# A change to a kernel

A Trainium2 kernel in raw Bass for eight cores. Each change is traced through the code before it is run; then its result is given, and at the end why.

## The inputs

From the reference program:

~~~python
kernel_name = 'mk_sandwich_d1_jaxref_1024_8fa582'
~~~

The reference program's inputs, by name, type and shape, before any split over the cores:

~~~text
L0_attn_x: float32 [8, 4096, 1024]
L0_ffn_slot_init: float32 [64, 1024]
L0_ffn_w1: float32 [2048, 512]
L0_ffn_b1: float32 [512]
L0_ffn_w2: float32 [512, 64]
L0_ffn_b2: float32 [64]
L0_ffn_tau: float32 [1]
L0_ffn_Wih: float32 [3072, 1024]
L0_ffn_Whh: float32 [3072, 1024]
L0_ffn_bih: float32 [3072]
L0_ffn_bhh: float32 [3072]
L0_ffn_wq: float32 [1024, 256]
L0_ffn_bq: float32 [256]
L0_ffn_wk: float32 [1024, 256]
L0_ffn_bk: float32 [256]
L0_ffn_wv: float32 [1024, 1024]
L0_ffn_bv: float32 [1024]
L0_ffn_ln_g: float32 [1024]
L0_ffn_ln_b: float32 [1024]
L0_ffn_wvp: float32 [1024, 1024]
L0_ffn_bvp: float32 [1024]
L0_ffn_wo: float32 [1024, 1024]
L0_ffn_bo: float32 [1024]
~~~

## The kernel

This version passes the check below. Parts that the changes do not touch are left out, as marked.

~~~python
import numpy as np
import ml_dtypes
import concourse.bass as bass
import concourse.mybir as mybir
from concourse.bass_utils import run_bass_kernel_spmd
from contextlib import ExitStack
F32 = mybir.dt.float32
BF16 = mybir.dt.bfloat16
AF = mybir.ActivationFunctionType
OP = mybir.AluOpType
AX = mybir.AxisListType.X
P = 128
NT = 32
NP = NT // 2
D = 1024
H = 512
NS = 64
DQ = 256
EPS = 1e-5
ROOT_EPS = EPS ** 0.5
NCORES = 8
NX1 = 5
NPAIRED = 12
NX3 = 8
GC = 4
NW = 3
NSP = 4
NMID = 3
NCHUNK = 52
NG = NCHUNK // GC
ROWS = ("bhr", "bhz", "bhn", "bir", "biz", "bin", "bv", "bvp", "g", "b", "bo")
NROW = 2 * len(ROWS)
SELECT = {"r": ("bhr", "bir"), "z": ("bhz", "biz"), "hn": ("bhn",), "in": ("bin",), "bv": ("bv",),
          "bvp": ("bvp",), "g": ("g",), "b": ("b",), "bo0": 0, "bo1": 1}
NSEL = len(SELECT)
def _build():
    nc = bass.Bass("TRN2", target_bir_lowering=False, dynamic_dma_scratch_size=4096)
    def din(name, shp, dt=F32):
        return nc.dram_tensor(name, shp, dt, kind="ExternalInput").ap()
    x_d = din("x", [NT * P, D])
    out_d = nc.dram_tensor("out", [NT * P, D], F32, kind="ExternalOutput").ap()
    w1a_d = din("w1a", [GC, P, D])
    w1b_d = din("w1b", [GC, P, D])
    w2_d = din("w2", [P, 4 * NS])
    b1_d = din("b1", [H])
    b2_d = din("b2", [NS])
    tau_d = din("tau", [1])
    st_d = din("slotT", [P, 8 * NS])
    spk_d = din("slotP", [P, H])
    whh_d = din("whh", [3, 2, GC, P, D])
    wmid_d = din("wmid", [NG, GC, P, D])
    x2_d = nc.dram_tensor("x2", [2 * NSP * P, D], F32, kind="Internal").ap()
    rows_d = din("rows", [NROW, H])
    bqk_d = din("bqk", [P, 4])
    cmat_d = din("c_mat", [P, 4 * P], BF16)
    ce2_d = din("c_e2", [P, NT])
    cps_d = din("c_ps", [P, P])
    csel_d = din("c_sel", [NS, NSEL * P], BF16)
    x_r = x_d.rearrange("(j p) c -> p j c", p=P)
    out_r = out_d.rearrange("(j p) c -> p j c", p=P)
    x2_r = x2_d.rearrange("(j p) c -> p j c", p=P)
    def row(ap, n, parts):
        return ap.rearrange("(o j) -> o j", o=1).broadcast_to((parts, n))
    es = ExitStack()
    with es:
        sbt = lambda name, shp, dt=F32: es.enter_context(nc.sbuf_tensor(name, shp, dt))
        sem = lambda name: es.enter_context(nc.semaphore(name))
# ... lines 68 to 83 left out
        nb = sbt("nb", [P, NT])
        tmp = sbt("tmp", [P, 8])
        smT = sbt("smT", [P, 8], BF16)
        smf = sbt("smf", [P, 8])
        crow = sbt("crow", [P, H], BF16)
        brow = sbt("brow", [NS, H], BF16)
        csel = sbt("csel", [NS, NSEL * P], BF16)
        tau = sbt("tau_s", [P, 1])
        itau = sbt("itau", [P, 1])
        dnr = mv[:, 0:1]
        bn6 = sbt("bn6", [P, 24])
        bqk = sbt("bqk_s", [P, 4])
        wsl = sbt("wsl", [P, NW * GC * D], BF16)
        x1b = sbt("x1b", [P, NX1 * D], BF16)
        tri, upr, one, eye = (cmat[:, k * P:(k + 1) * P] for k in range(4))
        R0 = es.enter_context(nc.psum_tensor("R0", [P, D], F32))
        R1 = es.enter_context(nc.psum_tensor("R1", [P, D], F32))
        R2 = es.enter_context(nc.psum_tensor("R2", [P, D], F32))
        R3 = es.enter_context(nc.psum_tensor("R3", [P, D], F32))
        RR = [R0, R1, R2, R3]
        SI = R2[:, 0:H]
        XB = R2[:, H:D].bitcast(BF16)
        BA = R3[:, 0:H]
        BB = R3[:, H:D]
        SPARE = R0[:, H:D]
        DN = R1[:, 0:1]
        ea = ExitStack()
        sba = lambda name, shp, dt=F32: ea.enter_context(nc.sbuf_tensor(name, shp, dt))
# ... lines 112 to 117 left out
        eb = db
# ... lines 119 to 128 left out
        sbm = lambda name, shp, dt=F32: em.enter_context(nc.sbuf_tensor(name, shp, dt))
        msl = sbm("msl", [P, NMID * GC * D], BF16)
        spk = x1b[:, 4 * D:5 * D].bitcast(F32)
        c_ps = sbm("cps", [P, P])
        aT = sbm("aT", [P, NP * P], BF16)
        siT = sbm("siT", [P, H], BF16)
        svd = sbm("svd", [P, D], BF16)
        snb = svd[:, 0:H]
        snT = svd[:, H:D]
        vb = siT
        svT = x1b[:, 4 * D:5 * D]
        svf = wsl[:, 8 * D:10 * D].bitcast(F32)
        qd = sbm("qd", [P, 2 * P], BF16)
        kTs = sbm("kTs", [P, 2 * NS], BF16)
        ebd = sbm("ebd", [P, P], BF16)
        ebT = sbm("ebT", [P, P], BF16)
        sm = sbm("smx", [P, 16])
        st3 = sbm("st3", [P, 4])
        em.close()
        pr = gh[:, 0:H]
        pz = gh[:, H:D]
        hn = gh[:, D:D + H]
        yv = pr
        def xs(j):
            return sb_x[:, j * D:(j + 1) * D]
        def x1s(j):
            return x1b[:, (j % NX1) * D:(j % NX1 + 1) * D]
        def x3s(j):
            return x3b[:, (j % NX3) * D:(j % NX3 + 1) * D]
        def pair(p):
            return sb_x[:, 2 * p * D:2 * (p + 1) * D]
        def slot(g):
            if NW <= g < NW + NSP:
                return pair(g - NW).bitcast(BF16)
            ten, k = ((wsl, g) if g < NW else (x1b, 0) if g == 7 else (msl, g - 8) if g < 11 else (wsl, g - 11))
            return ten[:, k * GC * D:(k + 1) * GC * D]
        def wch(c):
            return slot(c // GC)[:, (c % GC) * D:(c % GC + 1) * D]
        xTv = xT[:].rearrange("p (u c t k) -> p u c t k", u=2, t=2, k=P)
        s_xin = {a: sem(f"xin{a}") for a in (0, 1, *range(2, NT, 2))}
        s_wm = [sem(f"wm{g}") for g in range(NG)]
# ... lines 170 to 173 left out
        (s_st, s_w1a, s_w1b, s_w2, s_cmat, s_e2, s_tau, s_b1, s_b2, s_sel, s_bqk, s_spk, s_ps, s_out) = (
            sem(f"d_{n}") for n in ("st", "w1a", "w1b", "w2", "cmat", "e2", "tau", "b1", "b2", "sel", "bqk",
                                    "spk", "ps", "out"))
        s_set, s_r1, s_s2, s_r3, s_x3 = (sem(n) for n in ("set", "r1", "s2", "r3", "x3"))
        s_x1 = [sem("x1even"), sem("x1odd")]
        s_bn, s_agg, s_var, s_x2, s_xT = (sem(n) for n in ("bn", "agg", "var", "x2", "xT"))
        s_log, s_top, s_low, s_dist, s_wgt, s_al = (sem(n) for n in ("log", "top", "low", "dist", "wgt", "al"))
        s_smT, s_bhi, s_brow, s_itau, s_csum, s_crow = (
            sem(n) for n in ("smT", "bhi", "brow", "itau", "csum", "crow"))
        s_cum, s_tr, s_hA, s_hB, s_lg, s_si, s_gate, s_c0 = (
            sem(n) for n in ("cum", "tr", "hA", "hB", "lg", "si", "gate", "c0"))
        s_sqc, s_sqx, s_gA, s_gB, s_exp, s_gh = (
            sem(n) for n in ("sqc", "sqx", "gA", "gB", "exp", "gh"))
        (s_dn, s_siT0, s_pr, s_pz, s_pn, s_alT, s_snT0, s_qk, s_sc, s_pv, s_ebT0, s_sco, s_gb, s_psm, s_yT0, s_pvp, s_svT0,
         s_po) = (sem("m_" + n) for n in ("dn", "siT0", "pr", "pz", "pn", "alT", "snT0", "qk", "sc", "pv", "ebT0", "sco",
                                          "gb", "psm", "yT0", "pvp", "svT0", "po"))
        (s_siT, s_ebd0, s_gates, s_snT, s_qk1, s_soft, s_norm, s_yT, s_svT, s_mean, s_svd0) = (
            sem("m_" + n) for n in ("siT", "ebd0", "gates", "snT", "qk1", "soft", "norm", "yT", "svT", "mean", "svd0"))
        (s_tr_r, s_tr_z, s_tr_n, s_aT, s_eb, s_vb, s_svb, s_svT1, s_svf, s_svd1, s_yrs) = (
            sem("m_" + n) for n in ("tanh_r", "tanh_z", "tanh_n", "aT", "eb", "vb", "svb", "svT1", "svf", "svd1",
                                    "yrs"))
        s_tp, s_tq, s_tv, s_ts, s_tf = (sem("t_" + n) for n in ("prod", "sqr", "var", "scale", "sum"))
        def group(j):
            return j // 2 if j < NPAIRED else NPAIRED // 2 + (j - NPAIRED) // 4
        def group_size(j):
            return (2 if j % 2 else 0) if j < NPAIRED else (4 if j % 4 == 3 else 0)
        def xin(j):
            return s_xin[j if j < 2 else j - j % 2]
        FIRST, LAST = -4, NP + 6
        SPILL_AT = {4: 0, 5: 1, 6: 2, 7: 3}
        LOAD_AT = {8: (2,), 10: (0, 1), 11: (3,), 12: (4,), 13: (5,), 14: (6,)}
        GATE_AT = {5: 0, 7: 1, 9: 2}
        turns = list(range(2 * NSP, NT)) + list(range(2 * NSP))
        def by4(ap):
            return ap.rearrange("p (t s) -> p t s", s=NS)
        def sp_program(s):
            def load_x(a, n):
                s.dma_start(out=sb_x[:, a * D:(a + n) * D].rearrange("p (j c) -> p j c", c=D),
                            in_=x_r[:, a:a + n, :]).then_inc(s_xin[a], 16)
# ... lines 213 to 222 left out
            for i in range(FIRST, LAST):
                if i == NP:
                    s.dma_start(out=bqk[:], in_=bqk_d).then_inc(s_bqk, 16)
                    s.wait_ge(s_cum, NT)
                    s.dma_start(out=spk, in_=spk_d).then_inc(s_spk, 16)
# ... lines 228 to 239 left out
            s.wait_ge(s_sqx, NT)
            s.dma_start(out=c_ps[:], in_=cps_d).then_inc(s_ps, 16)
            for p in range(NSP):
                s.wait_ge(s_spill[p], 16)
                if p == 0:
                    s.wait_ge(s_pz, 2)
                elif p < 3:
                    s.wait_ge(s_pn, p)
                else:
                    s.wait_ge(s_qk, 1)
                s.wait_ge(s_wm[12], 16)
                s.dma_start(out=pair(p).rearrange("p (j c) -> p j c", c=D),
                            in_=x2_r[:, 2 * p:2 * p + 2, :]).then_inc(s_back[p], 16)
# ... lines 253 to 256 left out
        def pool_program(g):
            def load(name_sem, out, in_):
                g.dma_start(out=out, in_=in_).then_inc(name_sem, 16)
            def load_group(name_sem, out, in_):
                load(name_sem, out.rearrange("p (k c) -> p k c", c=D), in_.rearrange("k p c -> p k c"))
            def load_whh(n):
                for u in range(2):
                    load_group(s_whh[n][u], whh_at[n][:, u * GC * D:(u + 1) * GC * D], whh_d[n, u])
            def stats_pow(j):
                n = group_size(j)
                if n:
                    a = j - n + 1
                    g.wait_ge(s_var, group(j) + 1)
                    g.tensor_tensor(r1[:, a:j + 1], r1[:, a:j + 1], half[:, 0:n], op=OP.pow).then_inc(s_r1, 1)
            def make_x1(j):
                if not 0 <= j < NT:
                    return
                if j % (2 if j < NPAIRED else 4) == 0:
                    g.wait_ge(s_r1, group(j) + 1)
                if j >= NX1:
                    g.wait_ge(s_cum, j - NX1 + 3)
                g.tensor_scalar(x1s(j), xs(j), nm[:, j:j + 1], r1[:, j:j + 1],
                                op0=OP.add, op1=OP.mult).then_inc(s_x1[j % 2], 1)
            def scale2(j):
                if not 0 <= j < NT:
                    return
                g.wait_ge(s_sqc, j + 1)
                g.tensor_tensor(s2[:, j:j + 1], s2[:, j:j + 1], half[:, 0:1], op=OP.pow).then_inc(s_s2, 1)
            def make_x3(j):
# ... lines 286 to 296 left out
                g.tensor_scalar(x3s(j), xs(j), nm[:, j:j + 1], r3[:, j:j + 1],
                                op0=OP.add, op1=OP.mult).then_inc(s_x3, 1)
            load(s_st, sT[:], st_d)
            g.memset(rowf, 0.0).then_inc(s_set, 1)
# ... lines 301 to 338 left out
            g.wait_ge(s_hA, NP)
            load_group(s_wm[8], slot(8), wmid_d[8])
            g.wait_ge(s_lg, NP)
            load_group(s_wm[9], slot(9), wmid_d[9])
            g.wait_ge(s_si, NT)
            load_group(s_wm[10], slot(10), wmid_d[10])
            for n in (11, 12):
                g.wait_ge(s_pr, n - 10)
                load_group(s_wm[n], slot(n), wmid_d[n])
            g.wait_ge(s_norm, 8)
            g.tensor_tensor(sm[:, 10:11], sm[:, 9:10], half[:, 0:1], op=OP.pow).then_inc(s_yrs, 1)
            for u, j in enumerate(turns):
                g.wait_ge(s_tq, u + 1)
                g.tensor_scalar(s2[:, j:j + 1], sq[:, j:j + 1], EPS, 1.0, op0=OP.add, op1=OP.mult).then_inc(s_tv, 1)
                g.wait_ge(s_tv, u + 1)
                g.tensor_tensor(s2[:, j:j + 1], s2[:, j:j + 1], half[:, 0:1], op=OP.pow).then_inc(s_ts, 1)
        def dve_program(v):
            def stats(j):
                b = bn6[:, (j % 2) * 12:(j % 2) * 12 + 12]
# ... lines 358 to 363 left out
                if n:
# ... lines 365 to 368 left out
                    v.tensor_scalar(nb[:, a:j + 1], mvp[:, :, 0], -1.0 / 32.0, ROOT_EPS / 32.0,
                                    op0=OP.mult, op1=OP.add)
                    v.tensor_scalar(r1[:, a:j + 1], mvp[:, :, 1], EPS, None, op0=OP.add).then_inc(s_var, 1)
            def make_x2(j):
                if not 0 <= j < NT:
                    return
                v.wait_ge(s_s2, j + 1)
                v.scalar_tensor_tensor(xs(j), RR[j % 2][:], s2[:, j:j + 1], xs(j),
                                       op0=OP.mult, op1=OP.add).then_inc(s_x2, 1)
            def evac_t(j):
                if not 0 <= j < NT:
                    return
                v.wait_ge(s_tr, j + 1)
                v.tensor_copy(xTv[:, j // 2 % 2, :, j % 2, :],
                              XB.rearrange("p (c k) -> p c k", k=P)).then_inc(s_xT, 1)
            def top(i):
                if not 0 <= i < NP:
# ... lines 386 to 396 left out
                for t2 in range(2):
                    v.wait_ge(s_top, 2 * i + t2 + 1)
                    v.tensor_scalar(db[:, o + t2 * NS:o + (t2 + 1) * NS], lg[:, t2 * NS:(t2 + 1) * NS],
                                    m8[:, 8 * t2 + 7:8 * t2 + 8], -1e30, op0=OP.is_lt, op1=OP.mult).then_inc(s_low, 1)
                for t2 in range(2):
                    v.wait_ge(s_low, 2 * i + t2 + 1)
# ... lines 403 to 405 left out
            def weigh(i):
                if not (0 <= i < NP and i % 2):
                    return
                k = i // 2
                v.wait_ge(s_exp, k + 1)
                v.tensor_reduce(zb[:], by4(eb[:]), axis=AX, op=OP.add).then_inc(s_wgt, 1)
                v.wait_ge(s_wgt, 2 * k + 1)
                v.reciprocal(rz[:], zb[:]).then_inc(s_wgt, 1)
                v.wait_ge(s_wgt, 2 * k + 2)
                v.tensor_tensor(by4(alpha[:, 4 * k * NS:4 * (k + 1) * NS]), by4(eb[:]),
                                rz[:].unsqueeze(2).broadcast_to((P, 4, NS)), op=OP.mult).then_inc(s_al, 1)
            def slot_mean():
                v.wait_ge(s_st, 16)
                v.tensor_reduce(smf[:], by4(sT[:]), axis=AX, op=OP.add).then_inc(s_smT, 1)
                v.wait_ge(s_smT, 1)
                v.tensor_scalar(smT[:], smf[:], 1.0 / NS, None, op0=OP.mult).then_inc(s_smT, 1)
            def bias_rows():
                v.wait_ge(s_set, 4)
                v.wait_ge(s_rows[0], 16)
                v.wait_ge(s_rows[1], 16)
                v.tensor_copy(brow[0:32, :], rowf[0:32, :]).then_inc(s_brow, 1)
                v.tensor_copy(htb[32:64, H:D], rowf[32:64, :]).then_inc(s_bhi, 1)
                v.wait_ge(s_bhi, 1)
                v.tensor_tensor(brow[32:64, :], rowf[32:64, :], htb[32:64, H:D],
                                op=OP.subtract).then_inc(s_brow, 1)
            def tau_row():
                v.wait_ge(s_tau, 16)
                v.tensor_reduce(tmp[:, 0:1], tau[:], axis=AX, op=OP.max,
                                apply_absolute_value=True).then_inc(s_itau, 1)
                v.wait_ge(s_itau, 1)
                v.tensor_scalar(tmp[:, 1:2], tmp[:, 0:1], 0.1, None, op0=OP.add).then_inc(s_itau, 1)
                v.wait_ge(s_itau, 2)
                v.reciprocal(itau[:], tmp[:, 1:2]).then_inc(s_itau, 1)
            def const_row():
                v.wait_ge(s_c0, 1)
                v.wait_ge(s_b1, 16)
                v.tensor_tensor(b1r, SI[0:NS, :], b1r, op=OP.add).then_inc(s_csum, 1)
                v.wait_ge(s_csum, 1)
                v.tensor_copy(crow[0:1, :], b1r[0:1, :]).then_inc(s_crow, 1)
                v.tensor_copy(htb[32:33, 0:H], b1r[32:33, :]).then_inc(s_csum, 1)
                v.wait_ge(s_csum, 2)
                v.tensor_tensor(crow[32:33, :], b1r[32:33, :], htb[32:33, 0:H],
                                op=OP.subtract).then_inc(s_crow, 1)
            for i in range(FIRST, LAST):
# ... lines 450 to 474 left out
                make_x2(2 * i + 1)
            v.wait_ge(s_dn, 2)
            v.tensor_scalar(dnr, DN, 1e-8, None, op0=OP.add).then_inc(s_siT, 1)
            v.wait_ge(s_siT, 1)
            v.reciprocal(dnr, dnr).then_inc(s_siT, 1)
            v.wait_ge(s_siT, 2)
            v.wait_ge(s_si, NT)
            v.wait_ge(s_sqx, NT)
            v.tensor_scalar(snb, SI, dnr, None, op0=OP.mult).then_inc(s_siT, 1)
            def turned(dst, dup=1):
                xv = XB[:, 0:4 * P].rearrange("p (k h s) -> p k h s", h=2, s=NS)
                return dst.rearrange("p (h k u s) -> p k h u s", h=2, k=4, u=dup)[:, :, :, 0, :], xv
            v.memset(ebd[:], 0.0).then_inc(s_ebd0, 1)
            v.wait_ge(s_siT0, 1)
            v.tensor_copy(*turned(siT[:])).then_inc(s_siT, 1)
            v.wait_ge(s_pr, 2)
            v.wait_ge(s_gh, 3)
            v.tensor_tensor(pr, BA, pr, op=OP.add).then_inc(s_gates, 1)
            v.wait_ge(s_tr_r, 1)
            v.scalar_tensor_tensor(hn, pr, 1.0, hn, op0=OP.add, op1=OP.mult).then_inc(s_gates, 1)
            v.wait_ge(s_pz, 2)
            v.tensor_tensor(pz, BB, pz, op=OP.add).then_inc(s_gates, 1)
            v.wait_ge(s_pn, 2)
            v.wait_ge(s_gates, 2)
            v.scalar_tensor_tensor(hn, hn, 0.5, R0[:, 0:H], op0=OP.mult, op1=OP.add).then_inc(s_gates, 1)
            v.wait_ge(s_tr_z, 1)
            v.tensor_scalar(pr, pz, -0.5, 0.5, op0=OP.mult, op1=OP.add).then_inc(s_gates, 1)
            v.wait_ge(s_spk, 16)
            v.scalar_tensor_tensor(spk, pz, 1.0, spk, op0=OP.add, op1=OP.mult).then_inc(s_gates, 1)
            v.wait_ge(s_tr_n, 1)
            v.wait_ge(s_gates, 5)
            v.tensor_tensor(hn, hn, pr, op=OP.mult).then_inc(s_gates, 1)
            v.wait_ge(s_gates, 7)
            v.scalar_tensor_tensor(snb, spk, 0.5, hn, op0=OP.mult, op1=OP.add).then_inc(s_gates, 1)
            v.wait_ge(s_gates, 8)
            v.scalar_tensor_tensor(hn, spk, 0.5, hn, op0=OP.mult, op1=OP.add).then_inc(s_gates, 1)
            v.wait_ge(s_snT0, 1)
            v.tensor_copy(*turned(snT)).then_inc(s_snT, 1)
            v.wait_ge(s_qk, 1)
            v.wait_ge(s_bqk, 16)
            for k in range(2):
                v.tensor_scalar(qd[:, k * P:(k + 1) * P].rearrange("p (u s) -> p u s", s=NS),
                                R0[:, k * NS:(k + 1) * NS].unsqueeze(1).broadcast_to((P, 2, NS)), bqk[:, k:k + 1],
                                1.0 / 16.0, op0=OP.add, op1=OP.mult).then_inc(s_qk1, 1)
                v.tensor_scalar(kTs[:, k * NS:(k + 1) * NS], R0[:, (2 + k) * NS:(3 + k) * NS], bqk[:, 2 + k:3 + k],
                                None, op0=OP.add).then_inc(s_qk1, 1)
            v.wait_ge(s_sc, 1)
            v.tensor_reduce(sm[:, 0:1], R1[:, H:H + NS], axis=AX, op=OP.max).then_inc(s_soft, 1)
            v.wait_ge(s_soft, 1)
            v.tensor_scalar(sm[:, 1:2], sm[:, 0:1], -1.0, None, op0=OP.mult).then_inc(s_soft, 1)
            v.wait_ge(s_eb, 2)
            v.reciprocal(sm[:, 3:4], sm[:, 2:3]).then_inc(s_soft, 1)
            v.wait_ge(s_ebT0, 1)
            v.tensor_copy(ebT[:], XB[:, 0:P]).then_inc(s_soft, 1)
            v.wait_ge(s_sco, 1)
            v.wait_ge(s_soft, 3)
            v.wait_ge(s_gates, 9)
            v.scalar_tensor_tensor(yv, BB, sm[:, 3:4], hn, op0=OP.mult, op1=OP.add).then_inc(s_norm, 1)
            v.wait_ge(s_norm, 1)
            v.bn_stats(bn6[:, 0:6], yv).then_inc(s_norm, 1)
            v.wait_ge(s_norm, 2)
            v.bn_aggr(st3[:, 0:2], bn6[:, 0:6]).then_inc(s_norm, 1)
            v.wait_ge(s_norm, 3)
            v.tensor_tensor(st3[:, 2:3], st3[:, 0:1], st3[:, 0:1], op=OP.mult).then_inc(s_norm, 1)
            v.wait_ge(s_psm, 1)
            v.tensor_copy(sm[:, 4:7], R1[:, H:H + 3]).then_inc(s_norm, 1)
            v.wait_ge(s_norm, 5)
            v.tensor_scalar(sm[:, 7:8], sm[:, 4:5], -1.0, None, op0=OP.mult).then_inc(s_norm, 1)
            v.wait_ge(s_norm, 6)
            v.scalar_tensor_tensor(sm[:, 8:9], sm[:, 4:5], sm[:, 7:8], sm[:, 6:7],
                                   op0=OP.mult, op1=OP.add).then_inc(s_norm, 1)
            v.wait_ge(s_norm, 7)
            v.scalar_tensor_tensor(sm[:, 9:10], sm[:, 5:6], EPS, sm[:, 8:9],
                                   op0=OP.add, op1=OP.add).then_inc(s_norm, 1)
            v.wait_ge(s_gb, 2)
            v.scalar_tensor_tensor(yv, yv, sm[:, 7:8], SI, op0=OP.add, op1=OP.mult).then_inc(s_norm, 1)
            v.wait_ge(s_norm, 9)
            v.wait_ge(s_yrs, 1)
            v.scalar_tensor_tensor(snb, yv, sm[:, 10:11], R1[:, 0:H], op0=OP.mult, op1=OP.add).then_inc(s_norm, 1)
            v.wait_ge(s_yT0, 1)
            v.tensor_copy(*turned(siT[:])).then_inc(s_yT, 1)
            v.wait_ge(s_svT0, 1)
            v.tensor_copy(*turned(svT, 2)).then_inc(s_svT, 1)
            v.wait_ge(s_svf, 2)
            v.tensor_scalar(sm[:, 13:14], sm[:, 11:12], sm[:, 12:13], -1.0 / D,
                            op0=OP.add, op1=OP.mult).then_inc(s_mean, 1)
            v.wait_ge(s_mean, 1)
            v.tensor_scalar(svd[:, 0:H], svf[:, 0:H], sm[:, 13:14], None, op0=OP.add).then_inc(s_svd0, 1)
            for u, j in enumerate(turns):
                v.wait_ge(s_ts, u + 1)
                if j < 2 * NSP and j % 2 == 0:
                    v.wait_ge(s_back[j // 2], 16)
                v.scalar_tensor_tensor(xs(j), RR[u % 4][:], s2[:, j:j + 1], xs(j),
                                       op0=OP.mult, op1=OP.add).then_inc(s_tf, 1)
        def act_program(a):
            def load(name_sem, out, in_):
                a.dma_start(out=out, in_=in_).then_inc(name_sem, 16)
            def sq_c(j):
                if not 0 <= j < NT:
                    return
                if j == 0:
                    a.wait_ge(s_e2, 16)
                else:
                    a.wait_ge(s_sqc, j)
                a.wait_ge(s_cum, j + 1)
                a.activation(junk[:, 0:D], RR[j % 2][:], AF.Square, scale=1.0 / 32.0, bias=c_e2[:, j:j + 1],
                             accum_out=sq[:, j:j + 1]).then_inc(s_sqc, 1)
            def sq_x(j):
                if not 0 <= j < NT:
                    return
                a.wait_ge(s_x2, j + 1)
                if j:
                    a.wait_ge(s_sqx, j)
                a.activation(junk[:, D:2 * D], xs(j), AF.Square, scale=1.0 / 32.0, bias=nb[:, j:j + 1],
                             accum_out=vr[:, j:j + 1]).then_inc(s_sqx, 1)
            def gelu_a(i):
                if 0 <= i < NP:
                    a.wait_ge(s_hA, i + 1)
                    a.activation(htb[:, 0:H], BA, AF.Gelu).then_inc(s_gA, 1)
            def gelu_b(i):
                if 0 <= i < NP:
                    a.wait_ge(s_hB, i + 1)
                    a.activation(htb[:, H:D], BB, AF.Gelu).then_inc(s_gB, 1)
            def exps(i):
                if not (0 <= i < NP and i % 2):
                    return
                k = i // 2
                a.preload_act_table(AF.Exp)
                if k == 0:
                    a.wait_ge(s_itau, 3)
                a.wait_ge(s_dist, 4 * k + 4)
                a.activation(eb[:], db[:], AF.Exp, scale=itau[:]).then_inc(s_exp, 1)
                if k < NT // 4 - 1:
                    a.preload_act_table(AF.Gelu)
# ... lines 609 to 620 left out
            for i in range(FIRST, LAST):
                sq_c(2 * i)
                gelu_b(i - 3)
                if i in GATE_AT:
                    n = GATE_AT[i]
                    a.wait_ge(s_gate, n + 1)
                    a.activation(gh[:, n * H:(n + 1) * H], BB, AF.Identity).then_inc(s_gh, 1)
                gelu_a(i - 3)
                sq_x(2 * i - 1)
# ... lines 630 to 634 left out
            a.wait_ge(s_gates, 1)
            a.activation(pr, pr, AF.Tanh, scale=0.5).then_inc(s_tr_r, 1)
            a.wait_ge(s_gates, 3)
            a.activation(pz, pz, AF.Tanh, scale=0.5).then_inc(s_tr_z, 1)
            a.wait_ge(s_gates, 4)
            a.activation(hn, hn, AF.Tanh).then_inc(s_tr_n, 1)
            def keep_alpha_t(q):
                a.wait_ge(s_alT, q + 1)
                a.activation(aT[:, 4 * q * P:4 * (q + 1) * P], SPARE.bitcast(BF16)[:, 0:4 * P],
                             AF.Identity).then_inc(s_aT, 1)
            keep_alpha_t(0)
            keep_alpha_t(1)
            keep_alpha_t(2)
            a.wait_ge(s_soft, 2)
            for h in range(2):
                a.activation(ebd[h * NS:(h + 1) * NS, h * NS:(h + 1) * NS], R1[h * NS:(h + 1) * NS, H:H + NS], AF.Exp,
                             bias=sm[h * NS:(h + 1) * NS, 1:2],
                             accum_out=sm[h * NS:(h + 1) * NS, 2:3]).then_inc(s_eb, 1)
            keep_alpha_t(3)
            a.wait_ge(s_pv, 2)
            a.activation(vb[:], BA, AF.Identity).then_inc(s_vb, 1)
            a.wait_ge(s_pvp, 2)
            a.activation(vb[:], BA, AF.Identity).then_inc(s_svb, 1)
            a.wait_ge(s_svT, 1)
            a.activation(svT.rearrange("p (h k u s) -> p k h u s", h=2, k=4, u=2)[:, :, :, 1, :],
                         XB[:, 0:4 * P].rearrange("p (k h s) -> p k h s", h=2, s=NS), AF.Identity).then_inc(s_svT1, 1)
            for h in range(2):
                a.wait_ge(s_po, h + 1)
                a.activation(svf[:, h * H:(h + 1) * H], R0[:, h * H:(h + 1) * H], AF.Identity,
                             accum_out=sm[:, 11 + h:12 + h]).then_inc(s_svf, 1)
            a.wait_ge(s_mean, 1)
            a.activation(svd[:, H:D], svf[:, H:D], AF.Identity, bias=sm[:, 13:14]).then_inc(s_svd1, 1)
            for u, j in enumerate(turns):
                a.wait_ge(s_tp, u + 1)
                if u:
# ... lines 670 to 672 left out
        def pe_program(e):
            def cumsum(j):
                if not 0 <= j < NT:
                    return
                R = RR[j % 2]
                if j >= 2:
                    e.wait_ge(s_x2, j - 1)
                    for h in range(2):
                        e.matmul(R[:, h * H:(h + 1) * H], upr, x1s(j - 2)[:, h * H:(h + 1) * H],
                                 start=False, stop=False, skip_group_check=True)
                if j >= 1:
                    for h in range(2):
                        e.matmul(R[:, h * H:(h + 1) * H], one, x1s(j - 1)[:, h * H:(h + 1) * H],
                                 start=(j == 1), stop=False, skip_group_check=True)
                else:
                    e.wait_ge(s_cmat, 16)
                e.wait_ge(s_x1[j % 2], j // 2 + 1)
                e.matmul(R[:, 0:H], tri, x1s(j)[:, 0:H], start=(j == 0), stop=True, skip_group_check=True)
                e.matmul(R[:, H:D], tri, x1s(j)[:, H:D], start=(j == 0), stop=True,
                         skip_group_check=True).then_inc(s_cum, 1)
            def trans(j):
                if not 0 <= j < NT:
                    return
                e.wait_ge(s_x3, j + 1)
                if j % 2:
                    e.wait_ge(s_xT, j)
                for dc in range(8):
                    t = e.transpose(XB[:, dc * P:(dc + 1) * P], x3s(j)[:, dc * P:(dc + 1) * P], eye)
                t.then_inc(s_tr, 1)
            def hidden(i, bank, jcs):
                for q, jc in enumerate(jcs):
                    ob = bank[:, q * 2 * P:(q + 1) * 2 * P]
                    for dc in range(8):
                        e.matmul(ob, w1a[:, dc * H + jc * P:dc * H + (jc + 1) * P],
                                 xT[:, (8 * (i % 2) + dc) * 2 * P:(8 * (i % 2) + dc + 1) * 2 * P],
                                 start=(q == 0 and dc == 0), stop=False, skip_group_check=True)
                    if i == 0 and q == 0:
                        e.wait_ge(s_crow, 2)
                    t = e.matmul(ob, crow[:, jc * P:(jc + 1) * P], one.unsqueeze(1).broadcast_to((P, 2, P)),
                                 start=False, stop=True, skip_group_check=True)
                return t
            def hidden_a(i):
                if not 0 <= i < NP:
                    return
                if i >= 1:
                    e.wait_ge(s_dist, 2 * i)
                hidden(i, BA, (0, 1)).then_inc(s_hA, 1)
            def hidden_b(i):
                if not 0 <= i < NP:
                    return
                e.wait_ge(s_xT, 2 * i + 2)
                if i == 0:
                    e.wait_ge(s_w1a, 16)
                if i + 2 in GATE_AT:
                    e.wait_ge(s_gh, GATE_AT[i + 2] + 1)
                hidden(i, BB, (2, 3)).then_inc(s_hB, 1)
            def logits(i):
                if not 0 <= i < NP:
# ... lines 731 to 741 left out
            def slot_in(j):
                if not 0 <= j < NT:
                    return
                if j % 4 == 0:
                    e.wait_ge(s_al, j // 4 + 1)
                for h in range(2):
                    t = e.matmul(SI[h * NS:(h + 1) * NS, :], alpha[:, j * NS:(j + 1) * NS],
                                 x3s(j)[:, h * H:(h + 1) * H], start=(j == 0), stop=(j == NT - 1),
                                 skip_group_check=True)
                t.then_inc(s_si, 1)
            def add_rows(out, what, first=True):
                k = list(SELECT).index(what)
                return e.matmul(out, csel[:, k * P:(k + 1) * P], brow[:], start=first, stop=False,
                                skip_group_check=True)
            def gate_h(g):
# ... lines 757 to 761 left out
                for dc in range(8):
                    if dc % GC == 0:
                        e.wait_ge(s_whh[g][dc // GC], 16)
                    for h in range(2):
                        t = e.matmul(BB[h * NS:(h + 1) * NS, :], sT[:, dc * NS:(dc + 1) * NS],
# ... lines 767 to 769 left out
            def const_sum():
                e.wait_ge(s_w1b, 16)
                e.wait_ge(s_smT, 2)
                for dc in range(8):
                    t = e.matmul(SI[0:NS, :], smT[:, dc:dc + 1].broadcast_to((P, NS)), w1b[:, dc * H:(dc + 1) * H],
                                 start=(dc == 0), stop=(dc == 7))
                t.then_inc(s_c0, 1)
            def busy(n, bank):
                for _ in range(n):
                    e.matmul(bank, one, cmat[:], start=True, stop=True, skip_group_check=True)
            def weight_sum(tiles):
                for j in tiles:
                    for h in range(2):
                        t = e.matmul(DN[h * NS:(h + 1) * NS, :], alpha[:, j * NS:(j + 1) * NS], one[:, 0:1],
                                     start=(j == 0), stop=(j == NT - 1), skip_group_check=True)
                t.then_inc(s_dn, 1)
            for i in range(FIRST, LAST):
                if i == 2:
# ... lines 788 to 800 left out
                cumsum(2 * i + 1)
                logits(i - 3)
                slot_in(2 * i - 10)
                slot_in(2 * i - 9)
                hidden_b(i - 2)
                trans(2 * i - 2)
                cumsum(2 * i + 2)
                hidden_a(i - 2)
            busy(8, SPARE)
            def proj(bank, lhs, c0, done, first=False):
                for dc in range(8):
                    if dc % GC == 0:
                        e.wait_ge(s_wm[(c0 + dc) // GC], 16)
                    for h in range(2):
                        t = e.matmul(bank[h * NS:(h + 1) * NS, :], lhs[:, dc * NS:(dc + 1) * NS],
                                     wch(c0 + dc)[:, h * H:(h + 1) * H], start=(first and dc == 0),
                                     stop=(dc == 7), skip_group_check=True)
                    if dc % GC == GC - 1:
                        t.then_inc(done, 1)
            def alpha_t(q):
                if q:
                    e.wait_ge(s_aT, q)
                for k in range(4):
                    t = e.transpose(SPARE.bitcast(BF16)[:, k * P:(k + 1) * P],
                                    alpha[:, (4 * q + k) * P:(4 * q + k + 1) * P], eye)
                t.then_inc(s_alT, 1)
            def turn(src, done):
                for k in range(4):
                    t = e.transpose(XB[:, k * P:(k + 1) * P], src[:, k * P:(k + 1) * P], eye)
                t.then_inc(done, 1)
            e.wait_ge(s_siT, 3)
            turn(snb, s_siT0)
            e.wait_ge(s_siT, 4)
            proj(BA, siT, 0, s_pr, True)
            proj(BB, siT, 8, s_pz, True)
            add_rows(R0[:, 0:H], "in")
            proj(R0[:, 0:H], siT, 16, s_pn)
            alpha_t(0)
            e.wait_ge(s_gates, 3)
            busy(2, BB)
            alpha_t(1)
            busy(2, BB)
            e.wait_ge(s_gates, 8)
            turn(snb, s_snT0)
            e.wait_ge(s_snT, 1)
            e.wait_ge(s_wm[6], 16)
            for m in range(4):
                for dc in range(8):
                    o = (dc % 2) * H + m * P
                    t = e.matmul(R0[:, m * NS:(m + 1) * NS], wch(24 + dc // 2)[:, o:o + P],
                                 snT[:, dc * NS:(dc + 1) * NS], start=(m == 0 and dc == 0), stop=(dc == 7),
                                 skip_group_check=True)
            t.then_inc(s_qk, 1)
            alpha_t(2)
            busy(3, BB)
            e.wait_ge(s_qk1, 4)
            e.matmul(R1[:, H:H + NS], qd[:, 0:P], kTs[:, 0:NS], start=True, stop=False)
            e.matmul(R1[:, H:H + NS], qd[:, P:2 * P], kTs[:, NS:2 * NS], start=False, stop=True).then_inc(s_sc, 1)
            add_rows(BA, "bv")
            proj(BA, snT, 28, s_pv)
            e.wait_ge(s_eb, 2)
            e.wait_ge(s_ebd0, 1)
            e.transpose(XB[:, 0:P], ebd[:], eye).then_inc(s_ebT0, 1)
            alpha_t(3)
            busy(2, BB)
            e.wait_ge(s_soft, 4)
            e.wait_ge(s_vb, 1)
            e.matmul(BB, ebT[:], vb[:], start=True, stop=True).then_inc(s_sco, 1)
            add_rows(SI, "g").then_inc(s_gb, 1)
            add_rows(R1[:, 0:H], "b").then_inc(s_gb, 1)
            e.wait_ge(s_aT, 4)
            busy(4, SPARE)
            e.wait_ge(s_norm, 4)
            e.wait_ge(s_ps, 16)
            e.matmul(R1[:, H:H + 3], c_ps[:], st3[:, 0:3], start=True, stop=True).then_inc(s_psm, 1)
            busy(14, SPARE)
            e.wait_ge(s_norm, 10)
            turn(snb, s_yT0)
            busy(3, SPARE)
            add_rows(BA, "bvp")
            e.wait_ge(s_yT, 1)
            proj(BA, siT, 36, s_pvp)
            busy(3, SPARE)
            e.wait_ge(s_svb, 1)
            turn(vb, s_svT0)
            busy(4, SPARE)
            for h in range(2):
                add_rows(R0[:, h * H:(h + 1) * H], f"bo{h}")
            e.wait_ge(s_svT, 1)
            e.wait_ge(s_svT1, 1)
            for h in range(2):
                for dc in range(8):
                    if dc % GC == 0:
                        e.wait_ge(s_wm[(44 + dc) // GC], 16)
                    t = e.matmul(R0[:, h * H:(h + 1) * H], svT[:, dc * P:(dc + 1) * P],
                                 wch(44 + dc)[:, h * H:(h + 1) * H], start=False, stop=(dc == 7),
                                 skip_group_check=True)
                t.then_inc(s_po, 1)
            e.wait_ge(s_svd0, 1)
            e.wait_ge(s_svd1, 1)
            for u, j in enumerate(turns):
                R = RR[u % 4]
                r = (j % 2) * NS
                if u >= 4:
# ... lines 905 to 911 left out
        def _(s):
            sp_program(s)
        @blk.gpsimd
        def _(g):
            pool_program(g)
        @blk.vector
        def _(v):
            dve_program(v)
        @blk.scalar
        def _(a):
            act_program(a)
        @blk.tensor
        def _(e):
            pe_program(e)
# ... lines 926 to 944 left out
def _chunks(w):
    return np.ascontiguousarray(w.reshape(8, P, w.shape[1]))
def kernel(**inputs):
# ... lines 948 to 957 left out
    wmid = np.concatenate(
        [_chunks(np.ascontiguousarray(wihT[:, g * D:(g + 1) * D])) for g in range(3)]
        + [wqk.reshape(4, 2, P, H).transpose(0, 2, 1, 3).reshape(4, P, D)]
        + [_chunks(f[k]) for k in ("wv", "wvp", "wo")], axis=0)
    shared = {
        "w1a": two(f["w1"][:D]), "w1b": two(f["w1"][D:]), "w2": pm(f["w2"]),
        "b1": f["b1"], "b2": f["b2"], "tau": f["tau"],
        "slotT": pm(np.ascontiguousarray(f["slot_init"].T)),
        "slotP": np.concatenate([f["slot_init"][:, :H], f["slot_init"][:, H:]], axis=0),
        "whh": np.stack([_chunks(whhT[:, g * D:(g + 1) * D]) for g in range(3)]).reshape(3, 2, GC, P, D),
        "wmid": np.ascontiguousarray(wmid).reshape(NG, GC, P, D),
        "rows": np.concatenate([f["bhh"], f["bih"]] + [f[k] for k in ("bv", "bvp", "ln_g", "ln_b", "bo")])
        .reshape(NROW, H),
        "bqk": np.ascontiguousarray(np.concatenate([f["bq"].reshape(2, P), f["bk"].reshape(2, P)]).T),
        "c_mat": cm, "c_e2": e2, "c_ps": ps, "c_sel": sel,
    }
    in_maps = [dict(shared, x=np.ascontiguousarray(x[c])) for c in range(NCORES)]
    res = run_bass_kernel_spmd(nc, in_maps, core_ids=list(range(NCORES)))
    return np.stack([r["out"] for r in res.results], axis=0)
~~~

## The check

Each version is built for the chip and then run in the instruction-level simulator with its race detector on. The run must end, and the outputs must be finite and agree with the reference within bounds. A version can fail by a data race, a semaphore race, a deadlock, NaN or inf, wrong values, a read of memory that it has not written, or a refusal by the build. The simulator fills memory that was never written with NaN and refuses most reads of bytes that still belong to an earlier tile.

## Change 1, to the kernel above

~~~diff
--- before.py
+++ after.py
@@ -28,10 +28,10 @@
 NMID = 3
 NCHUNK = 52
 NG = NCHUNK // GC
-ROWS = ("bhr", "bhz", "bhn", "bir", "biz", "bin", "bv", "bvp", "g", "b", "bo")
+ROWS = ("bhr", "bhz", "bhn", "bir", "biz", "bin", "bv", "g", "b", "bo")
 NROW = 2 * len(ROWS)
 SELECT = {"r": ("bhr", "bir"), "z": ("bhz", "biz"), "hn": ("bhn",), "in": ("bin",), "bv": ("bv",),
-          "bvp": ("bvp",), "g": ("g",), "b": ("b",), "bo0": 0, "bo1": 1}
+          "g": ("g",), "b": ("b",), "bo0": 0, "bo1": 1}
 NSEL = len(SELECT)
 def _build():
     nc = bass.Bass("TRN2", target_bir_lowering=False, dynamic_dma_scratch_size=4096)
@@ -51,7 +51,7 @@
     wmid_d = din("wmid", [NG, GC, P, D])
     x2_d = nc.dram_tensor("x2", [2 * NSP * P, D], F32, kind="Internal").ap()
     rows_d = din("rows", [NROW, H])
-    bqk_d = din("bqk", [P, 4])
+    bqk_d = din("bqk", [P, 12])
     cmat_d = din("c_mat", [P, 4 * P], BF16)
     ce2_d = din("c_e2", [P, NT])
     cps_d = din("c_ps", [P, P])
@@ -92,7 +92,7 @@
         itau = sbt("itau", [P, 1])
         dnr = mv[:, 0:1]
         bn6 = sbt("bn6", [P, 24])
-        bqk = sbt("bqk_s", [P, 4])
+        bqk = sbt("bqk_s", [P, 12])
         wsl = sbt("wsl", [P, NW * GC * D], BF16)
         x1b = sbt("x1b", [P, NX1 * D], BF16)
         tri, upr, one, eye = (cmat[:, k * P:(k + 1) * P] for k in range(4))
@@ -143,7 +143,7 @@
         ebd = sbm("ebd", [P, P], BF16)
         ebT = sbm("ebT", [P, P], BF16)
         sm = sbm("smx", [P, 16])
-        st3 = sbm("st3", [P, 4])
+        st3 = sbm("st3", [P, 6])
         em.close()
         pr = gh[:, 0:H]
         pz = gh[:, H:D]
@@ -184,13 +184,12 @@
             sem(n) for n in ("cum", "tr", "hA", "hB", "lg", "si", "gate", "c0"))
         s_sqc, s_sqx, s_gA, s_gB, s_exp, s_gh = (
             sem(n) for n in ("sqc", "sqx", "gA", "gB", "exp", "gh"))
-        (s_dn, s_siT0, s_pr, s_pz, s_pn, s_alT, s_snT0, s_qk, s_sc, s_pv, s_ebT0, s_sco, s_gb, s_psm, s_yT0, s_pvp, s_svT0,
-         s_po) = (sem("m_" + n) for n in ("dn", "siT0", "pr", "pz", "pn", "alT", "snT0", "qk", "sc", "pv", "ebT0", "sco",
-                                          "gb", "psm", "yT0", "pvp", "svT0", "po"))
+        (s_dn, s_siT0, s_pr, s_pz, s_pn, s_alT, s_snT0, s_qk, s_sc, s_pv, s_ebT0, s_sco, s_gb, s_psm, s_yT0, s_pvp, s_po) = (sem("m_" + n) for n in ("dn", "siT0", "pr", "pz", "pn", "alT", "snT0", "qk", "sc", "pv", "ebT0", "sco",
+                                          "gb", "psm", "yT0", "pvp", "po"))
         (s_siT, s_ebd0, s_gates, s_snT, s_qk1, s_soft, s_norm, s_yT, s_svT, s_mean, s_svd0) = (
             sem("m_" + n) for n in ("siT", "ebd0", "gates", "snT", "qk1", "soft", "norm", "yT", "svT", "mean", "svd0"))
-        (s_tr_r, s_tr_z, s_tr_n, s_aT, s_eb, s_vb, s_svb, s_svT1, s_svf, s_svd1, s_yrs) = (
-            sem("m_" + n) for n in ("tanh_r", "tanh_z", "tanh_n", "aT", "eb", "vb", "svb", "svT1", "svf", "svd1",
+        (s_tr_r, s_tr_z, s_tr_n, s_aT, s_eb, s_vb, s_svf, s_svd1, s_yrs) = (
+            sem("m_" + n) for n in ("tanh_r", "tanh_z", "tanh_n", "aT", "eb", "vb", "svf", "svd1",
                                     "yrs"))
         s_tp, s_tq, s_tv, s_ts, s_tf = (sem("t_" + n) for n in ("prod", "sqr", "var", "scale", "sum"))
         def group(j):
@@ -345,7 +344,7 @@
             for n in (11, 12):
                 g.wait_ge(s_pr, n - 10)
                 load_group(s_wm[n], slot(n), wmid_d[n])
-            g.wait_ge(s_norm, 8)
+            g.wait_ge(s_norm, 6)
             g.tensor_tensor(sm[:, 10:11], sm[:, 9:10], half[:, 0:1], op=OP.pow).then_inc(s_yrs, 1)
             for u, j in enumerate(turns):
                 g.wait_ge(s_tq, u + 1)
@@ -481,10 +480,12 @@
             v.wait_ge(s_si, NT)
             v.wait_ge(s_sqx, NT)
             v.tensor_scalar(snb, SI, dnr, None, op0=OP.mult).then_inc(s_siT, 1)
-            def turned(dst, dup=1):
+            def turned(dst):
                 xv = XB[:, 0:4 * P].rearrange("p (k h s) -> p k h s", h=2, s=NS)
-                return dst.rearrange("p (h k u s) -> p k h u s", h=2, k=4, u=dup)[:, :, :, 0, :], xv
+                return dst.rearrange("p (h k s) -> p k h s", h=2, k=4), xv
             v.memset(ebd[:], 0.0).then_inc(s_ebd0, 1)
+            v.memset(st3[:, 3:4], 0.0).then_inc(s_ebd0, 1)
+            v.memset(st3[:, 4:5], EPS).then_inc(s_ebd0, 1)
             v.wait_ge(s_siT0, 1)
             v.tensor_copy(*turned(siT[:])).then_inc(s_siT, 1)
             v.wait_ge(s_pr, 2)
@@ -537,24 +538,24 @@
             v.wait_ge(s_norm, 3)
             v.tensor_tensor(st3[:, 2:3], st3[:, 0:1], st3[:, 0:1], op=OP.mult).then_inc(s_norm, 1)
             v.wait_ge(s_psm, 1)
-            v.tensor_copy(sm[:, 4:7], R1[:, H:H + 3]).then_inc(s_norm, 1)
+            v.tensor_scalar(sm[:, 7:8], R1[:, H:H + 1], -1.0, None, op0=OP.mult).then_inc(s_norm, 1)
             v.wait_ge(s_norm, 5)
-            v.tensor_scalar(sm[:, 7:8], sm[:, 4:5], -1.0, None, op0=OP.mult).then_inc(s_norm, 1)
-            v.wait_ge(s_norm, 6)
-            v.scalar_tensor_tensor(sm[:, 8:9], sm[:, 4:5], sm[:, 7:8], sm[:, 6:7],
+            v.scalar_tensor_tensor(sm[:, 9:10], R1[:, H:H + 1], sm[:, 7:8], R1[:, H + 1:H + 2],
                                    op0=OP.mult, op1=OP.add).then_inc(s_norm, 1)
-            v.wait_ge(s_norm, 7)
-            v.scalar_tensor_tensor(sm[:, 9:10], sm[:, 5:6], EPS, sm[:, 8:9],
-                                   op0=OP.add, op1=OP.add).then_inc(s_norm, 1)
             v.wait_ge(s_gb, 2)
             v.scalar_tensor_tensor(yv, yv, sm[:, 7:8], SI, op0=OP.add, op1=OP.mult).then_inc(s_norm, 1)
-            v.wait_ge(s_norm, 9)
+            v.wait_ge(s_norm, 7)
             v.wait_ge(s_yrs, 1)
             v.scalar_tensor_tensor(snb, yv, sm[:, 10:11], R1[:, 0:H], op0=OP.mult, op1=OP.add).then_inc(s_norm, 1)
             v.wait_ge(s_yT0, 1)
             v.tensor_copy(*turned(siT[:])).then_inc(s_yT, 1)
-            v.wait_ge(s_svT0, 1)
-            v.tensor_copy(*turned(svT, 2)).then_inc(s_svT, 1)
+            for m in range(2):
+                v.wait_ge(s_pvp, m + 1)
+                v.tensor_tensor(svT[:, m * GC * P:(m + 1) * GC * P].rearrange("p (k u s) -> p k u s", u=2, s=NS),
+                                BA[:, m * GC * NS:(m + 1) * GC * NS].rearrange("p (k s) -> p k s", s=NS)
+                                .unsqueeze(2).broadcast_to((P, GC, 2, NS)),
+                                bqk[:, 4 + m * GC:4 + (m + 1) * GC].unsqueeze(2).unsqueeze(3)
+                                .broadcast_to((P, GC, 2, NS)), op=OP.add).then_inc(s_svT, 1)
             v.wait_ge(s_svf, 2)
             v.tensor_scalar(sm[:, 13:14], sm[:, 11:12], sm[:, 12:13], -1.0 / D,
                             op0=OP.add, op1=OP.mult).then_inc(s_mean, 1)
@@ -650,14 +651,9 @@
                 a.activation(ebd[h * NS:(h + 1) * NS, h * NS:(h + 1) * NS], R1[h * NS:(h + 1) * NS, H:H + NS], AF.Exp,
                              bias=sm[h * NS:(h + 1) * NS, 1:2],
                              accum_out=sm[h * NS:(h + 1) * NS, 2:3]).then_inc(s_eb, 1)
-            keep_alpha_t(3)
             a.wait_ge(s_pv, 2)
             a.activation(vb[:], BA, AF.Identity).then_inc(s_vb, 1)
-            a.wait_ge(s_pvp, 2)
-            a.activation(vb[:], BA, AF.Identity).then_inc(s_svb, 1)
-            a.wait_ge(s_svT, 1)
-            a.activation(svT.rearrange("p (h k u s) -> p k h u s", h=2, k=4, u=2)[:, :, :, 1, :],
-                         XB[:, 0:4 * P].rearrange("p (k h s) -> p k h s", h=2, s=NS), AF.Identity).then_inc(s_svT1, 1)
+            keep_alpha_t(3)
             for h in range(2):
                 a.wait_ge(s_po, h + 1)
                 a.activation(svf[:, h * H:(h + 1) * H], R0[:, h * H:(h + 1) * H], AF.Identity,
@@ -807,8 +803,8 @@
                 cumsum(2 * i + 2)
                 hidden_a(i - 2)
             busy(8, SPARE)
-            def proj(bank, lhs, c0, done, first=False):
-                for dc in range(8):
+            def proj(bank, lhs, c0, done, a=0, b=8, first=False):
+                for dc in range(a, b):
                     if dc % GC == 0:
                         e.wait_ge(s_wm[(c0 + dc) // GC], 16)
                     for h in range(2):
@@ -828,18 +824,18 @@
                 for k in range(4):
                     t = e.transpose(XB[:, k * P:(k + 1) * P], src[:, k * P:(k + 1) * P], eye)
                 t.then_inc(done, 1)
+            add_rows(R0[:, 0:H], "in")
             e.wait_ge(s_siT, 3)
             turn(snb, s_siT0)
             e.wait_ge(s_siT, 4)
-            proj(BA, siT, 0, s_pr, True)
-            proj(BB, siT, 8, s_pz, True)
-            add_rows(R0[:, 0:H], "in")
+            proj(BA, siT, 0, s_pr, first=True)
+            proj(BB, siT, 8, s_pz, first=True)
             proj(R0[:, 0:H], siT, 16, s_pn)
             alpha_t(0)
             e.wait_ge(s_gates, 3)
             busy(2, BB)
             alpha_t(1)
-            busy(2, BB)
+            add_rows(BA, "bv")
             e.wait_ge(s_gates, 8)
             turn(snb, s_snT0)
             e.wait_ge(s_snT, 1)
@@ -852,12 +848,11 @@
                                  skip_group_check=True)
             t.then_inc(s_qk, 1)
             alpha_t(2)
-            busy(3, BB)
+            proj(BA, snT, 28, s_pv, 0, GC)
             e.wait_ge(s_qk1, 4)
             e.matmul(R1[:, H:H + NS], qd[:, 0:P], kTs[:, 0:NS], start=True, stop=False)
             e.matmul(R1[:, H:H + NS], qd[:, P:2 * P], kTs[:, NS:2 * NS], start=False, stop=True).then_inc(s_sc, 1)
-            add_rows(BA, "bv")
-            proj(BA, snT, 28, s_pv)
+            proj(BA, snT, 28, s_pv, GC, 8)
             e.wait_ge(s_eb, 2)
             e.wait_ge(s_ebd0, 1)
             e.transpose(XB[:, 0:P], ebd[:], eye).then_inc(s_ebT0, 1)
@@ -869,29 +864,37 @@
             add_rows(SI, "g").then_inc(s_gb, 1)
             add_rows(R1[:, 0:H], "b").then_inc(s_gb, 1)
             e.wait_ge(s_aT, 4)
+            e.wait_ge(s_ps, 16)
+            e.wait_ge(s_ebd0, 3)
+            e.matmul(R1[:, H:H + 2], c_ps[:], st3[:, 3:5], start=True, stop=False, skip_group_check=True)
             busy(4, SPARE)
+            e.wait_ge(s_norm, 3)
+            e.matmul(R1[:, H:H + 2], c_ps[:], st3[:, 0:2], start=False, stop=False, skip_group_check=True)
             e.wait_ge(s_norm, 4)
-            e.wait_ge(s_ps, 16)
-            e.matmul(R1[:, H:H + 3], c_ps[:], st3[:, 0:3], start=True, stop=True).then_inc(s_psm, 1)
-            busy(14, SPARE)
-            e.wait_ge(s_norm, 10)
-            turn(snb, s_yT0)
-            busy(3, SPARE)
-            add_rows(BA, "bvp")
-            e.wait_ge(s_yT, 1)
-            proj(BA, siT, 36, s_pvp)
-            busy(3, SPARE)
-            e.wait_ge(s_svb, 1)
-            turn(vb, s_svT0)
-            busy(4, SPARE)
+            e.matmul(R1[:, H + 1:H + 2], c_ps[:], st3[:, 2:3], start=False, stop=True,
+                     skip_group_check=True).then_inc(s_psm, 1)
+            busy(8, SPARE)
             for h in range(2):
                 add_rows(R0[:, h * H:(h + 1) * H], f"bo{h}")
-            e.wait_ge(s_svT, 1)
-            e.wait_ge(s_svT1, 1)
+            e.wait_ge(s_norm, 8)
+            turn(snb, s_yT0)
+            busy(3, BB)
+            e.wait_ge(s_wm[9], 16)
+            e.wait_ge(s_wm[10], 16)
+            e.wait_ge(s_yT, 1)
+            for m in range(8):
+                for dc in range(8):
+                    t = e.matmul(BA[:, m * NS:(m + 1) * NS], wch(36 + dc)[:, m * P:(m + 1) * P],
+                                 siT[:, dc * NS:(dc + 1) * NS], start=(m == 0 and dc == 0), stop=(dc == 7),
+                                 skip_group_check=True)
+                if m % GC == GC - 1:
+                    t.then_inc(s_pvp, 1)
+            busy(2, BB)
             for h in range(2):
                 for dc in range(8):
                     if dc % GC == 0:
                         e.wait_ge(s_wm[(44 + dc) // GC], 16)
+                        e.wait_ge(s_svT, dc // GC + 1)
                     t = e.matmul(R0[:, h * H:(h + 1) * H], svT[:, dc * P:(dc + 1) * P],
                                  wch(44 + dc)[:, h * H:(h + 1) * H], start=False, stop=(dc == 7),
                                  skip_group_check=True)
@@ -966,9 +969,9 @@
         "slotP": np.concatenate([f["slot_init"][:, :H], f["slot_init"][:, H:]], axis=0),
         "whh": np.stack([_chunks(whhT[:, g * D:(g + 1) * D]) for g in range(3)]).reshape(3, 2, GC, P, D),
         "wmid": np.ascontiguousarray(wmid).reshape(NG, GC, P, D),
-        "rows": np.concatenate([f["bhh"], f["bih"]] + [f[k] for k in ("bv", "bvp", "ln_g", "ln_b", "bo")])
+        "rows": np.concatenate([f["bhh"], f["bih"]] + [f[k] for k in ("bv", "ln_g", "ln_b", "bo")])
         .reshape(NROW, H),
-        "bqk": np.ascontiguousarray(np.concatenate([f["bq"].reshape(2, P), f["bk"].reshape(2, P)]).T),
+        "bqk": np.ascontiguousarray(np.concatenate([f["bq"].reshape(2, P), f["bk"].reshape(2, P), f["bvp"].reshape(8, P)]).T),
         "c_mat": cm, "c_e2": e2, "c_ps": ps, "c_sel": sel,
     }
     in_maps = [dict(shared, x=np.ascontiguousarray(x[c])) for c in range(NCORES)]
~~~

### Trace

1. Hunks in order.
- `ROWS`, `SELECT`, host `rows`: "bvp" removed. NROW goes 22 to 20 and NSEL 11 to 10.
- `bqk`: 4 to 12 columns in DRAM and SBUF. The host adds `bvp.reshape(8, P)`.
- `st3`: 4 to 6 columns.
- Semaphores svT0, svb, svT1 are dropped.
- Pool waits `s_norm` 6 instead of 8.
- `turned` loses `dup`. Two `st3` memsets are added on `s_ebd0`.
- DVE norm chain shortened, and it now reads R1 (PSUM) directly.
- DVE builds `svT` from BA in two halves on `s_pvp`.
- ACT: the svb and svT1 copies go, and `keep_alpha_t(3)` moves after `vb`.
- PE: `proj` gets a range; `add_rows` "in", "bv" and "bo" move; the statistics become three matmuls; pvp becomes a transposed product in BA; `busy` counts and banks change.

2. Rows and biases. 2·10 = 20 rows fit the 32 hi rows of `brow`. `list(SELECT).index(what)` follows the shorter dict, and no `add_rows(..., "bvp")` remains. The builder of `csel` and the row loads are left out. `bqk[:, 4 + m * GC:...]` selects columns 4..7 and 8..11, which are bvp chunks 0..7 after the `.T`. DVE already passed `v.wait_ge(s_bqk, 16)`. The values line up.

3. Space: `bqk` grows by 32 bytes and `st3` by 8. The total cannot be formed from the printed lines, and the growth of these two is small.

4. "in" now writes R0[:, 0:H] before the `s_siT` wait. Could tile 30's cumsum still be read there? `trans(31)` waits `s_x3` 32. `make_x3(31)` reads `xs(31)`, the product of `make_x2(31)`, which follows `make_x2(30)` on DVE. That one itself waited for `s_s2`, hence for `sq_c(30)`. Both readers of R0 precede, although the body of `make_x3` is partly left out.

5. "bv" into BA: its old reader is `v.tensor_tensor(pr, BA, pr...)`, gates count 1. PE has passed `e.wait_ge(s_gates, 3)`. `proj(BA, snT, 28, s_pv, 0, GC)` runs dc 0..3 and increments to 1; `GC, 8` increments to 2. `first=False`, so both add onto the bias. The qk scores go to R1, another bank, in between, and `snT` is guarded by `s_snT` 1.

6. ACT order: is there a cycle? ACT waits `s_pv` 2, writes `vb`, then waits `s_alT` 4. PE sends pv 2, the ebd transpose, `alpha_t(3)`, and only then waits `s_vb`, and later `s_aT` 4. `alpha_t(3)` needs `s_aT` 3, reached by `keep_alpha_t(2)`. There is no cycle.

7. Norm counts: yv 1, bn_stats 2, bn_aggr 3, square 4, sm7 5, sm9 6, yv 7, snb 8. Pool's 6, DVE's 5 and 7, and PE's 3, 4 and 8 all match. The first matmul reads `st3[:, 3:5]` = (0, EPS) after `s_ebd0` 3. The second adds mean and variance; the third adds the squared mean to column H+1. If the unprinted `c_ps` averages, column H+1 holds var + mean² + EPS, and sm9 is the right formula. The wait of 1 on `s_ebd0` for `ebd` is met by the first memset of one queue.

8. Is the operand pair of sm9 legal? `v.scalar_tensor_tensor(sm[:, 9:10], R1[:, H:H + 1], sm[:, 7:8], R1[:, H + 1:H + 2]` has two tensor inputs in PSUM. The Trainium skill's PSUM page says a VectorE instruction may take at most one, and that the second is read as zeros without an error. On the chip sm9 would become −mean², whose power could yield NaN. The removed `tensor_copy(sm[:, 4:7], R1...)` used to avoid this. Whether the build or simulator enforces it is not shown, so this remains a real fault with an uncertain symptom.

9. `busy` and "bo": `s_aT` 4 frees SPARE, and `s_qk1` 4 freed R0's lower bank. `busy(3, BB)` follows `s_norm` 8, past the yv read of BB. These writes are ordered.

10. The new pvp product. BA is `R3[:, 0:H]`, 512 fp32 columns, exactly one 2 KiB bank. PE trips: m=0 writes columns 0..63 with start at dc 0; m=3 writes 192..255 and increments `s_pvp` to 1. PE then goes straight to m=4, columns 256..319, and continues to m=7, columns 448..511, where `s_pvp` becomes 2. The bits are cleared once at m=0, so later m overwrite first and then add; the values are right.

11. DVE in that time: at m=0 it executes `v.wait_ge(s_pvp, m + 1)`, satisfied at 1, then reads `BA[:, 0:256]` on all 128 partitions. Does anything hold PE off BA during that read? The loop over m has no wait inside it; the three waits (`s_wm[9]`, `s_wm[10]`, `s_yT` 1) stand before it. PE's next wait on `s_svT` is in the output projection, after m=7 and `busy(2, BB)`. So 32 matmuls (m=4..7, 8 each) write the bank while DVE reads it. The columns are disjoint, but the PSUM page states that disjoint columns of one bank and quadrant still collide, with wrong reads, and that guarding must be by bank × quadrant. The old version waited for the whole bank: ACT waited `s_pvp` 2 before reading BA, and even its second XB read was serialized after DVE by `s_svT`. Nothing closes this suspicion.

12. The second half is fine: DVE's m=1 waits `s_pvp` 2, all BA writes complete. `svT` bytes are shared with `spk`, last read earlier on DVE. PE's `s_svT` waits of 1 at dc 0 and 2 at dc 4 match the halves. BA's next writer, R3 in the turns, follows `s_svd0`, which descends from the svT work.

13. Weighing: the synchronization and counts hold except at BA, where a PE write and a DVE read of one bank are unordered on every schedule. The two-PSUM-input instruction is the other fault; it could lead to a refusal, or to NaN, if enforced. It is met earlier in program order, but the supported statement is that it reports no error, whereas a bank conflict is something the check names. The forecast is a PSUM bank conflict on BA between the pvp matmuls for m=4..7 and the first DVE read.

Verdict before the run: it fails with a data race (chance of passing: 22 in 100).

### Result

The version was refused by the build.

~~~text
ValueError: I-1333: both tensor inputs of this Vector instruction are in PSUM, and the engine takes the second as zeros. Copy one of them to SBUF first
  line 978, in kernel: res = run_bass_kernel_spmd(nc, in_maps, core_ids=list(range(NCORES)))
~~~

## Trying a fix

Step 8 found it: I-1333 names the `sm[:, 9:10]` instruction, whose inputs `R1[:, H:H + 1]` and `R1[:, H + 1:H + 2]` both lie in PSUM. One must be copied to SBUF under a counted wait. Step 11's collision on BA is closed too, by waiting for the whole bank.

~~~diff
--- before.py
+++ after.py
@@ -540,6 +540,8 @@
             v.wait_ge(s_psm, 1)
             v.tensor_scalar(sm[:, 7:8], R1[:, H:H + 1], -1.0, None, op0=OP.mult).then_inc(s_norm, 1)
+            v.tensor_copy(sm[:, 6:7], R1[:, H + 1:H + 2]).then_inc(s_soft, 1)
             v.wait_ge(s_norm, 5)
-            v.scalar_tensor_tensor(sm[:, 9:10], R1[:, H:H + 1], sm[:, 7:8], R1[:, H + 1:H + 2],
+            v.wait_ge(s_soft, 5)
+            v.scalar_tensor_tensor(sm[:, 9:10], R1[:, H:H + 1], sm[:, 7:8], sm[:, 6:7],
                                    op0=OP.mult, op1=OP.add).then_inc(s_norm, 1)
             v.wait_ge(s_gb, 2)
@@ -551,5 +553,5 @@
             v.tensor_copy(*turned(siT[:])).then_inc(s_yT, 1)
             for m in range(2):
-                v.wait_ge(s_pvp, m + 1)
+                v.wait_ge(s_pvp, 2)
                 v.tensor_tensor(svT[:, m * GC * P:(m + 1) * GC * P].rearrange("p (k u s) -> p k u s", u=2, s=NS),
                                 BA[:, m * GC * NS:(m + 1) * GC * NS].rearrange("p (k s) -> p k s", s=NS)
~~~

With column H+1 in `sm[:, 6:7]`, the sm9 instruction keeps one PSUM tensor input, and no `s_norm` count moves. `s_soft` stood at 4, so the copy makes 5, and its earlier waits stay met. Both BA reads now follow all 64 pvp matmuls, while `s_svT` still rises by halves. No bytes are added. The remaining risk is a left-out line, such as the `csel` builder or the space total, or an operand form refused later. Chance of passing: 83 in 100.

The patched version passed the check.

The run confirms that the build now accepts the norm chain and that the results agree; nothing was run on a chip. The I-1333 message itself names no operands and only line 978, the call in `kernel`; that the `sm[:, 9:10]` instruction is meant follows from the printed code and from the patched version passing. The patch cures the fault with one small copy. Waiting for `s_pvp` 2 also keeps DVE off BA until PE has finished there, which gives up the overlap of the first `svT` half with the matmuls for m=4..7. No run tested that hunk alone, so its need for the check is unproven.

## Why change 1 failed

A VectorE instruction may take at most one tensor input from PSUM, as the message and the Trainium skill's PSUM page both state. `sm[:, 7:8]` is a per-partition scalar and does not count. Before the change, `v.tensor_copy(sm[:, 4:7], R1[:, H:H + 3])` brought the statistics to SBUF first, so the instructions that made `sm[:, 7:8]`, `sm[:, 8:9]` and `sm[:, 9:10]` read no PSUM. The change deleted that copy.

On a chip. The build refuses this version, so no program exists and nothing reaches a chip.

The trace in hindsight. Step 8 found the fault and quoted the rule, but closed with "Whether the build or simulator enforces it is not shown". Step 13 then ranked the BA conflict first, although a refused build runs nothing. Its reason, that "a bank conflict is something the check names", does not carry that rank: the check's list has a data race, and it does have a refusal by the build. The operand pair is fixed when the kernel is built, so it did not depend on any schedule and deserved the first rank.

The BA suspicion of steps 10 and 11 was not tested: the simulator never ran the failing version, and the patched version closes it together with the first fault. It remains well founded by the bank rule, since the pvp loop has no wait after m=3 and DVE read BA at `s_pvp` 1.

Step 1 miscounted NSEL: `SELECT` has ten entries before the change and nine after it, so NSEL goes 10 to 9, not 11 to 10. The refusal does not turn on this.

To carry over. When a change removes a PSUM-to-SBUF copy and feeds PSUM slices straight into a VectorE instruction, count that instruction's PSUM tensor inputs; two of them is a certain build refusal here and ranks before any fault that needs a run.
